# Per-token attention across heads, followed by a gated FP4 feed-forward layer

A Trainium2 kernel in raw Bass, and a series of changes to it. Each change is traced through the code, then its result is given.

The kernel first walks eight blocks of 512 tokens through `attention_blocks`, a software pipeline in which the engines work on blocks `i`, `b` and `c` at once: the tensor engine projects, the vector engine rotates and reduces angles, the scalar engine takes sines and roots, and GpSimd forms differences and products. It then runs 64 feed-forward steps, eight chunks of the hidden width times eight blocks, while the next chunk's FP4 weights are dequantised into the other half of `WB`. The operands of the projections and the feed-forward products are kept as F16 high and low halves, so such a product is three matmuls per K tile, listed in `HALVES`. The working buffers are views that `carve` cuts out of a few SBUF tensors, and one view often reuses the bytes of an earlier phase. Ordering between engines is by explicit semaphores: each counts completed instructions or, by 16, completed DMAs, and `Own` counts the vector engine's own results where it reads them back.

## The inputs

The reference program's inputs, by name, type and shape:

~~~text
L0_attn_hidden_states: float32 [2, 2048, 512]
L0_attn_Wq: float32 [512, 512]
L0_attn_bq: float32 [512]
L0_attn_Wk: float32 [256, 512]
L0_attn_bk: float32 [256]
L0_attn_Wv: float32 [256, 512]
L0_attn_bv: float32 [256]
L0_attn_Wo: float32 [512, 512]
L0_attn_bo: float32 [512]
L0_attn_rand_matrix: float32 [16, 32]
L0_ffn_gate_W_packed: int32 [4096, 256]
L0_ffn_gate_scales: float32 [4096, 16]
L0_ffn_up_W_packed: int32 [4096, 256]
L0_ffn_up_scales: float32 [4096, 16]
L0_ffn_down_W_packed: int32 [512, 2048]
L0_ffn_down_scales: float32 [512, 128]
~~~

## The kernel

This version passes the check below. Parts that the changes do not touch are left out, as marked.

~~~python
from contextlib import ExitStack
import concourse.bass as bass
from concourse import mybir
ALU = mybir.AluOpType
ACT = mybir.ActivationFunctionType
AX = mybir.AxisListType
F32 = mybir.dt.float32
F16 = mybir.dt.float16
I32 = mybir.dt.int32
U16 = mybir.dt.uint16
ds = bass.ds
P = 128
HID = 512
HEADS = 16
KV_HEADS = 8
D = HID // HEADS
E = D // 2
BATCH = 2
SEQ = 2048
TOKENS = BATCH * SEQ
MLP = 4096
TB = 512
BLOCKS = TOKENS // TB
GROUP = HEADS // KV_HEADS
TT = TB // P
TILES = TOKENS // P
KT = HID // P
KVW = KV_HEADS * D
QKV = HID + 2 * KVW
CH = 512
CHUNKS = MLP // CH
NT = CH // P
STEPS = CHUNKS * BLOCKS
AW = (KV_HEADS + HEADS) * E
HH = HEADS // 2
UPB = 2 * TT
WCH = 3 * 2 * CH
UNITS = 8
UC = WCH // UNITS
HALVES = ((0, 0), (0, 1), (1, 0))
W_SCALE = 256.0
O_SCALE = 64.0
X1_SCALE = 1024.0
FFN_SCALE = 256.0
INTER_SCALE = 0.25
FP4_BITS = 2.0 ** 14
LN_EPS = 1e-5
NORM_EPS = 1e-6
TWO_PI_HI = 6.28125
TWO_PI_LO = 0.0019353071795864769
ROUND = 1.5 * 2.0 ** 23
PI_SAFE = 3.1415925
GELU_C = 0.7978845608028654
GELU_A = 0.044715
RSQRT_SEED = float(0x5F3759DF)
C_IDENT = 0
C_ONES4 = C_IDENT + P
C_SIGN = C_ONES4 + 4
C_BIAS = C_SIGN + 1
C_SCALE = C_BIAS + 6
C_END = C_SCALE + 2 * P
JOBS = (("k0", 0), ("k1", 128), ("q0", 256), ("q1", 384), ("q2", 512), ("q3", 640), ("v0", 768), ("v1", 768))
QK = 6
LOAD_ORDER = (2, 3, 0, 1)
JB = 3
class Own:
    def __init__(self, eng, sem, base):
        self.eng, self.sem, self.base, self.n = eng, sem, base, 0
    def signal(self, ins):
        ins.then_inc(self.sem, 1)
        self.n += 1
    def wait(self):
        self.eng.wait_ge(self.sem, self.base + self.n)
    def done(self, ins):
        self.signal(ins)
        self.wait()
def build(nc, xblk, x, wqkv_d, wo_d, r_d, consts_d, bv_d, bo_d, tables_d, codes_d, scales_d, out):
    with ExitStack() as ctx:
        def sb(name, cols, dt=F32):
            return ctx.enter_context(nc.sbuf_tensor(name, [P, cols], dt))
        def sem(name):
            return ctx.enter_context(nc.semaphore(name))
        XB = 2 * KT * TB
        XT = sb("XT", BLOCKS * XB, F16)
        ACC = sb("ACC", TILES * HID)
        WPAR = 2 * 2 * WCH
        WB = sb("WB", 2 * WPAR, F16)
        T2 = sb("T2", 4608)
        DQ = sb("DQ", 2560)
        def carve(t, off, cols, dt=F32):
            size = 2 if t.dtype == F16 else 4
            nbytes = cols * (2 if dt in (F16, U16) else 4)
            v = t[:, off // size:(off + nbytes) // size]
            return v if t.dtype == dt else v.bitcast(dt)
        def xt(i, half, kt, lo=0, n=TB):
            return XT[:, ds(i * XB + ((half * KT + kt) * TB + lo), n)]
        def xt_half(i, half):
            return XT[:, ds(i * XB + half * KT * TB, KT * TB)].rearrange("p (k n) -> p k n", k=KT)
        def acc(i, tt):
            return ACC[:, ds(i * (TT * HID) + tt * HID, HID)]
        def weight(par, m, kt, half, lo, n):
            return WB[:, ds(par + ((kt % 2) * 2 * WCH + half * WCH + (m * 2 + kt // 2) * CH + lo), n)]
        wqkv = carve(WB, 0, 2 * KT * QKV, F16).rearrange("p (h k n) -> p h k n", h=2, k=KT)
# ... lines 104 to 117 left out
        small = carve(T2, 7232, 128)
        oT = carve(T2, 7744, 2 * 2 * KT * P, F16).rearrange("p (b s k n) -> p b s k n", b=2, s=2, k=KT)
        score = carve(T2, 11840, 2 * HH * KV_HEADS).rearrange("p (b n) -> p b n", b=2)
        turns = carve(T2, 12352, AW)
        o = [carve(t, at, TT * HH * D).rearrange("p (h t d) -> p h t d", h=HH, t=TT) for t, at in ((T2, 13888), (ACC, 61440))]
        bo = carve(DQ, 8192, HID)
        gbuf = carve(T2, 0, 2 * TB).rearrange("p (b n) -> p b n", b=2)
        zbuf = carve(T2, 4096, 2 * TB).rearrange("p (b n) -> p b n", b=2)
        inter = carve(T2, 8192, 4 * 2 * TB // 2).bitcast(F16).rearrange("p (s h n) -> p s h n", s=4, h=2)
        stat = carve(T2, 16384, 64)
        raw = carve(DQ, 0, UC, I32)
        scl = carve(DQ, 1536, UC)
        c16 = carve(DQ, 3072, UC, U16)
# ... lines 131 to 137 left out
        def stats(tt):
            return small[:, 16 * tt:16 * tt + 16]
        x1_d = nc.dram_tensor("x1_scratch", (TT, 2 + BLOCKS, P, HID), F32).ap()
        bank = [ctx.enter_context(nc.psum_tensor(f"bank{b}", [P, 512], F32))[:, :] for b in range(8)]
        job, feat, otp, att, trp = bank[0:JB], bank[3:5], bank[5], bank[6], bank[7]
        gate, up, down = bank[0:2], bank[2:4], bank[4:8]
        constants_loaded = sem("constants_loaded")
        wraw_loaded = sem("wraw_loaded")
        wqkv_hi = sem("wqkv_hi")
        wqkv_lo = sem("wqkv_lo")
        prepared = sem("prepared")
        wo_hi = sem("wo_hi")
        wo_lo = sem("wo_lo")
        x_loaded = sem("x_loaded")
        x_hi = sem("x_hi")
        x_lo = sem("x_lo")
        tab_loaded = sem("tab_loaded")
        job_ready = sem("job_ready")
# ... lines 156 to 200 left out
        out_written = sem("out_written")
        own_early = sem("vector_own_early")
        own_late = sem("vector_own_late")
        own_dq = sem("vector_own_dequant")
        own_ffn = sem("vector_own_ffn")
        own_ln = sem("vector_own_layernorm")
        OWN_EARLY, OWN_LATE, OWN_DQ, OWN_FFN, OWN_LN = 6 * TT, UPB, 6, 2 * NT, 20
        block = ctx.enter_context(nc.Block())
        def ge(eng, semaphore, value):
            if not isinstance(value, int) or value > 0:
                eng.wait_ge(semaphore, value)
        def attention_blocks(eng, body):
            body(0, None, None, True)
            body(1, 0, None, True)
            with eng.Fori(2, BLOCKS - 1) as i:
                body(i, i - 1, i - 2, True)
            body(BLOCKS - 1, BLOCKS - 2, BLOCKS - 3, False)
            body(None, BLOCKS - 1, BLOCKS - 2, False)
            body(None, None, BLOCKS - 1, False)
        def in_order(order, first, second, i, b, c):
            for step, n in order:
                at = i if step in first else b if step in second or n < 2 else c
                if at is not None:
                    step(at, n)
        def ffn_steps(eng, body, before_sums=None):
            body(0, False, True, False)
            if before_sums:
                before_sums()
            with eng.Fori(1, STEPS - BLOCKS) as g:
                body(g, True, True, False)
            body(STEPS - BLOCKS, True, False, False)
            with eng.Fori(STEPS - BLOCKS + 1, STEPS) as g:
                body(g, True, False, True)
        @block.sync
        def _(sp):
            sp.dma_start(wraw.rearrange("p k n -> p (k n)"), wqkv_d).then_inc(wraw_loaded, 16)
            sp.dma_start(cst, consts_d).then_inc(constants_loaded, 16)
            sp.dma_start(rdir.rearrange("p c n -> p (c n)"), r_d).then_inc(constants_loaded, 16)
            sp.dma_start(bv, bv_d.partition_broadcast(P)).then_inc(constants_loaded, 16)
            sp.dma_start(bo, bo_d.partition_broadcast(P)).then_inc(constants_loaded, 16)
            sp.dma_start(woraw.rearrange("p k n -> p (k n)"), wo_d).then_inc(constants_loaded, 16)
            def one(blocks, i):
                if isinstance(i, int):
                    return blocks[i]
                return blocks[ds(i, 1)].rearrange("o p n -> (o p) n")
            def load_x(i, shift=0):
                ge(sp, x_lo, i + shift)
                sp.dma_start(xs, one(xblk[shift:], i)).then_inc(x_loaded, 16)
            def load_table(i, shift=0):
                ge(sp, job_used, len(JOBS) * (i + (shift - 1)) + QK)
                sp.dma_start(tab.rearrange("p c n -> p (c n)"), one(tables_d[shift:], i)).then_inc(tab_loaded, 16)
            def load_tile(i, tt):
                sp.dma_start(xtile[:, tt, :], one(x[LOAD_ORDER.index(tt)], i)).then_inc(
                    xtile_loaded[tt], 16)
# ... lines 255 to 258 left out
            def store_x1(b, tt, at):
                sp.wait_ge(tr_ready, b * TT + (tt + 1))
                sp.dma_start(at, xtile[:, tt, :]).then_inc(x1_stored[tt], 16)
            def body(i, b, c, following):
                if following:
                    load_x(i, 1)
                if c is not None:
                    for tt in (2, 3):
                        store_x1(c, tt, one(x1_d[tt], i) if i is not None else x1_d[tt, 2 + c])
                        if b is not None:
                            sp.wait_ge(x1_stored[tt], 16 * (c + 1))
                            load_tile(b, tt)
                if following:
                    load_table(i, 1)
                if b is not None:
                    for tt in (0, 1):
                        store_x1(b, tt, one(x1_d[tt, 1:], i) if i is not None else x1_d[tt, 2 + b])
                        if i is not None:
                            sp.wait_ge(x1_stored[tt], 16 * (b + 1))
                            load_tile(i, tt)
            attention_blocks(sp, body)
            def load_codes(u):
                sp.wait_ge(c16_ready, u)
                sp.dma_start(raw, codes_d[ds(u, 1), :, :].rearrange("o p n -> (o p) n")).then_inc(codes_loaded, 16)
                sp.wait_ge(w32_ready, 2 * u)
                sp.dma_start(scl, scales_d[ds(u, 1), :, :].rearrange("o p n -> (o p) n")).then_inc(scales_loaded, 16)
# ... lines 285 to 303 left out
        def _(pool):
            def split_lo(i):
                pool.wait_ge(x_hi, i + 1)
                nc.gpsimd.tensor_tensor(XT[:, ds(i * XB + KT * TB, KT * TB)], xs, XT[:, ds(i * XB, KT * TB)],
                                        ALU.subtract).then_inc(x_lo, 1)
            def difference(b, u):
                n, tt, half = b * UPB + u, u % TT, u // TT
                ge(pool, score_ready, n - 1)
                at = (b & 1) * (TT * AW) + tt * AW
                q = ang[:, ds(at + (KV_HEADS + half * HH) * E, HH * E)]
                k = ang[:, ds(at, KV_HEADS * E)]
                shape = [P, HH, KV_HEADS, E]
                nc.gpsimd.tensor_tensor(
                    dif[u % 2].rearrange("p (h g e) -> p h g e", h=HH, g=KV_HEADS),
                    q.rearrange("p (h e) -> p h e", e=E).unsqueeze(2).to_broadcast(shape),
                    k.rearrange("p (g e) -> p g e", e=E).unsqueeze(1).to_broadcast(shape),
                    ALU.subtract).then_inc(dif_ready, 1)
            def product(b, u):
                n, tt = b * UPB + u, u % TT
                ge(pool, o_ready, n - 1)
                pool.wait_ge(score_ready, n + 1)
                shape = [P, HH, D, KV_HEADS]
                nc.gpsimd.tensor_tensor(
                    prod[u % 2].rearrange("p (h d g) -> p h d g", h=HH, g=KV_HEADS),
                    score[:, u % 2, :].rearrange("p (h g) -> p h g", g=KV_HEADS).unsqueeze(2).to_broadcast(shape),
                    v[:, tt, :].rearrange("p (g d) -> p d g", d=D).unsqueeze(1).to_broadcast(shape),
                    ALU.mult).then_inc(prod_ready, 1)
            def body(i, b, c, following):
                if b is not None:
                    pool.wait_ge(ang_ready, (b + 1) * TT)
                    difference(b, 0)
                    difference(b, 1)
                    pool.wait_ge(job_used, (b + 1) * len(JOBS))
                    for u in range(UPB):
                        product(b, u)
                        if u + 2 < UPB:
                            difference(b, u + 2)
                        if u == 3 and following:
                            split_lo(i + 1)
                elif following:
                    split_lo(i + 1)
            pool.wait_ge(constants_loaded, 16 * 5)
            pool.wait_ge(wo_lo, KT)
            split_lo(0)
            attention_blocks(pool, body)
            def weight_lo_half(u, nib):
                pool.wait_ge(weight_hi, 2 * u + (nib + 1))
                par = ((u >> 3) & 1) * WPAR
                col = nib * 2 * WCH
                at = par + (u & 7) * UC
                nc.gpsimd.tensor_tensor(WB[:, ds(at + (col + WCH), UC)], w32, WB[:, ds(at + col, UC)],
                                        ALU.subtract).then_inc(weight_lo, 1)
            with pool.Fori(0, UNITS) as u:
                weight_lo_half(u, 0)
                weight_lo_half(u, 1)
            def body(g, add, dequantise, normalise):
                for nt in range(NT):
                    pool.wait_ge(inter_hi, g * NT + (nt + 1))
                    nc.gpsimd.tensor_tensor(inter[:, nt, 1, :], zbuf[:, nt % 2, :], inter[:, nt, 0, :],
                                            ALU.subtract).then_inc(inter_lo, 1)
                    if dequantise and nt >= 2:
                        weight_lo_half(g + UNITS, nt - 2)
            ffn_steps(pool, body)
        @block.scalar
        def _(act):
            for k in range(KT):
                act.wait_ge(wraw_loaded, 16)
                nc.scalar.activation(wqkv[:, 0, k, :], wraw[:, k, :], ACT.Copy, scale=W_SCALE).then_inc(wqkv_hi, 1)
            for k in range(KT):
                act.wait_ge(constants_loaded, 16 * 5)
                nc.scalar.activation(wo[:, 0, k, :], woraw[:, k, :], ACT.Copy, scale=W_SCALE).then_inc(wo_hi, 1)
            act.wait_ge(prepared, 1)
            def square(i, k):
                act.wait_ge(job_ready, i * len(JOBS) + (k + 1))
                ge(act, feat_ready, i * TT)
                nc.scalar.activation(ring[:, k, 2, :], job[k % JB], ACT.Square,
                                     bias=biases[:, k:k + 1]).then_inc(squared, 1)
            def sine(b, u):
                n = b * UPB + (u + 1)
                act.wait_ge(dif_ready, n)
                nc.scalar.activation(dif[u % 2], dif[u % 2], ACT.Sin, scale=0.5).then_inc(sin_ready, 1)
                act.wait_ge(sin_ready, n)
                nc.scalar.activation(dif[u % 2], dif[u % 2], ACT.Square).then_inc(sin2_ready, 1)
            def turned_hi(b, tt):
                t = b * TT + tt
                act.wait_ge(ot_ready, t + 1)
                ge(act, att_ready, t - 1)
                nc.scalar.activation(oT[:, tt % 2, 0, :, :].rearrange("p k n -> p (k n)"), otp, ACT.Copy,
                                     scale=O_SCALE).then_inc(ot_hi, 1)
            def deviation(b, tt):
                act.wait_ge(var_ready, b * TT + (tt + 1))
                nc.scalar.activation(stats(tt)[:, 8:9], stats(tt)[:, 7:8], ACT.Sqrt, bias=ln_eps).then_inc(std_ready, 1)
            def keep_hi(b, tt):
                act.wait_ge(tr_ready, b * TT + (tt + 1))
                nc.scalar.activation(xt_half(b, 0)[:, :, tt * P:tt * P + P],
                                     trp.rearrange("p (k n) -> p k n", k=KT), ACT.Copy,
                                     scale=X1_SCALE).then_inc(x1_hi, 1)
            def root(i, tt):
                act.wait_ge(feat_ready, i * TT + (tt + 1))
                ge(act, feat_used, i * TT + (tt - 1))
                nc.scalar.activation(norms[:, tt % 2, :], feat[tt % 2][:, AW:AW + KV_HEADS + HEADS],
                                     ACT.Sqrt).then_inc(norm_ready, 1)
            def split_hi(i, n=0):
                act.wait_ge(x_loaded, 16 * (i + 1))
                nc.scalar.activation(XT[:, ds(i * XB, KT * TB)], xs, ACT.Copy).then_inc(x_hi, 1)
            def split_next(i, n):
                split_hi(i + 1)
            SCALAR_ORDER = (
# ... lines 412 to 415 left out
                (keep_hi, 1), (sine, 7), (root, 3))
            def body(i, b, c, following):
                order = SCALAR_ORDER if following else [s for s in SCALAR_ORDER if s[0] is not split_next]
                in_order(order, (square, root, split_next), (sine,), i, b, c)
            split_hi(0)
            attention_blocks(act, body)
            def narrow(u):
                act.wait_ge(codes_loaded, 16 * (u + 1))
                act.wait_ge(w32_ready, 2 * u)
                nc.scalar.activation(c16, raw.bitcast(U16).rearrange("p (n two) -> p n two", two=2)[:, :, 0],
                                     ACT.Copy).then_inc(c16_ready, 1)
            def weight_hi_half(u, nib):
                act.wait_ge(w32_ready, 2 * u + (nib + 1))
                at = ((u >> 3) & 1) * WPAR + (u & 7) * UC + nib * 2 * WCH
                nc.scalar.activation(WB[:, ds(at, UC)], w32, ACT.Copy).then_inc(weight_hi, 1)
            act.wait_ge(att_ready, TILES)
            with act.Fori(0, UNITS) as u:
                narrow(u)
                weight_hi_half(u, 0)
                weight_hi_half(u, 1)
            def body(g, add, dequantise, normalise):
                for nt in range(NT):
                    b = nt % 2
                    act.wait_ge(gate_ready, g * NT + (nt + 1))
                    ge(act, inter_ready, g * NT + (nt - 1))
                    ge(act, inter_lo, g * NT + (nt - 1))
                    nc.scalar.activation(gbuf[:, b, :], gate[b], ACT.Copy,
                                         scale=1.0 / (X1_SCALE * FFN_SCALE)).then_inc(gate_copied, 1)
                    nc.scalar.activation(zbuf[:, b, :], gate[b], ACT.Square,
                                         scale=1.0 / (X1_SCALE * FFN_SCALE)).then_inc(gate_squared, 1)
                    act.wait_ge(z_ready, g * NT + (nt + 1))
                    nc.scalar.activation(zbuf[:, b, :], zbuf[:, b, :], ACT.Tanh, scale=GELU_C).then_inc(tanh_ready, 1)
                    act.wait_ge(inter_ready, g * NT + (nt + 1))
                    if not isinstance(g, int) or g > 0:
                        act.wait_ge(down_ready, g * NT * TT + (nt - NT + 1) * TT)
                    nc.scalar.activation(inter[:, nt, 0, :], zbuf[:, b, :], ACT.Copy).then_inc(inter_hi, 1)
                    if dequantise and nt == 1:
                        narrow(g + UNITS)
                    if dequantise and nt >= 2:
                        if nt == 2:
                            act.wait_ge(down_ready, (g >> 3) * (BLOCKS * NT * TT))
                        weight_hi_half(g + UNITS, nt - 2)
            ffn_steps(act, body)
        @block.vector
        def _(dve):
            dve.wait_ge(constants_loaded, 16 * 5)
            nc.vector.memset(ln_eps, LN_EPS * (O_SCALE * W_SCALE) ** 2)
            nc.vector.tensor_scalar(rdir[:, 1, :], rdir[:, 1, :], cst[:, C_SIGN:C_SIGN + 1], None, ALU.mult)
            nc.vector.tensor_scalar(biases, cst[:, C_BIAS:C_BIAS + 6], W_SCALE, None, ALU.mult).then_inc(prepared, 1)
            dve.wait_ge(prepared, 1)
            for k in range(KT):
                dve.wait_ge(wqkv_hi, k + 1)
                nc.vector.scalar_tensor_tensor(wqkv[:, 1, k, :], wraw[:, k, :], W_SCALE, wqkv[:, 0, k, :],
                                               ALU.mult, ALU.subtract).then_inc(wqkv_lo, 1)
            for k in range(KT):
                dve.wait_ge(wo_hi, k + 1)
                nc.vector.scalar_tensor_tensor(wo[:, 1, k, :], woraw[:, k, :], W_SCALE, wo[:, 0, k, :],
                                               ALU.mult, ALU.subtract).then_inc(wo_lo, 1)
            dve.wait_ge(wqkv_lo, KT)
            def rotate(i, k, own):
                if k == 0:
                    dve.wait_ge(tab_loaded, 16 * (i + 1))
                dve.wait_ge(squared, i * QK + (k + 1))
                ge(dve, feat_ready, i * TT)
                for c in range(2):
                    last = nc.vector.scalar_tensor_tensor(ring[:, k, c, :], job[k % JB], biases[:, k:k + 1],
                                                          tab[:, c, :], ALU.add, ALU.mult)
                last.then_inc(job_used, 1)
            def value(i, pair, own):
                k = QK + pair
                dve.wait_ge(job_ready, i * len(JOBS) + (k + 1))
                ge(dve, prod_ready, i * UPB - 2 * (1 - pair))
                nc.vector.scalar_tensor_tensor(
                    v[:, 2 * pair:2 * pair + 2, :], job[k % JB].rearrange("p (t n) -> p t n", t=2), 1.0 / W_SCALE,
                    bv.unsqueeze(1).to_broadcast([P, 2, KVW]), ALU.mult, ALU.add).then_inc(job_used, 1)
            def normalise(i, tt, own):
                dve.wait_ge(norm_ready, i * TT + (tt + 1))
                r = norms[:, tt % 2, :]
                own.done(nc.vector.tensor_scalar(r, r, NORM_EPS * W_SCALE, None, ALU.max))
                own.done(nc.vector.reciprocal(r, r))
                if tt == 0:
                    ge(dve, dif_ready, (i - 1) * UPB)
                mine = ang[:, ds((i & 1) * (TT * AW) + tt * AW, AW)]
                nc.vector.tensor_tensor(
                    mine.rearrange("p (h e) -> p h e", e=E),
                    feat[tt % 2][:, 0:AW].rearrange("p (h e) -> p h e", e=E),
                    r.unsqueeze(2).to_broadcast([P, KV_HEADS + HEADS, E]), ALU.mult).then_inc(feat_used, 1)
                dve.wait_ge(feat_used, i * TT + (tt + 1))
                own.done(nc.vector.tensor_scalar(turns, mine, 1.0 / (2.0 * 3.141592653589793), ROUND, ALU.mult, ALU.add))
                own.done(nc.vector.tensor_scalar(turns, turns, ROUND, None, ALU.subtract))
                for part in (TWO_PI_HI, TWO_PI_LO):
                    own.done(nc.vector.scalar_tensor_tensor(mine, turns, -part, mine, ALU.mult, ALU.add))
                nc.vector.tensor_scalar(mine, mine, PI_SAFE, -PI_SAFE, ALU.min, ALU.max).then_inc(ang_ready, 1)
            def scores(b, u, own):
                n = b * UPB + u
                dve.wait_ge(sin2_ready, n + 1)
                ge(dve, prod_ready, n - 1)
                own.done(nc.vector.tensor_reduce(score[:, u % 2, :], dif[u % 2].rearrange("p (n e) -> p n e", e=E),
                                                 AX.X, ALU.add))
                nc.vector.tensor_scalar(score[:, u % 2, :], score[:, u % 2, :], -2.0 * GROUP / D, GROUP * E / D,
                                        ALU.mult, ALU.add).then_inc(score_ready, 1)
            def sum_heads(b, u, own):
                n, tt, half = b * UPB + u, u % TT, u // TT
                dve.wait_ge(prod_ready, n + 1)
                ge(dve, ot_ready, b * TT - 2 * (1 - half))
                nc.vector.tensor_reduce(o[half][:, :, tt, :],
                                        prod[u % 2].rearrange("p (h d g) -> p h d g", h=HH, g=KV_HEADS),
                                        AX.X, ALU.add).then_inc(o_ready, 1)
            def turned_lo(b, tt, own):
                dve.wait_ge(ot_hi, b * TT + (tt + 1))
                nc.vector.scalar_tensor_tensor(oT[:, tt % 2, 1, :, :].rearrange("p k n -> p (k n)"), otp, O_SCALE,
                                               oT[:, tt % 2, 0, :, :].rearrange("p k n -> p (k n)"),
                                               ALU.mult, ALU.subtract).then_inc(ot_lo, 1)
            def moments(b, tt, own):
                t1 = b * TT + (tt + 1)
                dve.wait_ge(att_ready, t1)
                nc.vector.bn_stats(stats(tt)[:, 0:6], att).then_inc(moments_taken, 1)
                dve.wait_ge(moments_taken, t1)
                nc.vector.memset(scratch, 0.0)
                nc.vector.bn_aggr(stats(tt)[:, 6:8], stats(tt)[:, 0:6]).then_inc(var_ready, 1)
            def first_norm(b, tt, own):
                dve.wait_ge(std_ready, b * TT + (tt + 1))
                nc.vector.reciprocal(stats(tt)[:, 9:10], stats(tt)[:, 8:9]).then_inc(inverse_ready, 1)
                dve.wait_ge(inverse_ready, b * TT + (tt + 1))
                nc.vector.tensor_scalar(xtile[:, tt, :], att, stats(tt)[:, 6:7], stats(tt)[:, 9:10],
                                        ALU.subtract, ALU.mult).then_inc(x1_ready, 1)
            def keep_lo(b, tt, own):
                dve.wait_ge(x1_hi, b * TT + (tt + 1))
                nc.vector.scalar_tensor_tensor(
                    xt_half(b, 1)[:, :, tt * P:tt * P + P], trp.rearrange("p (k n) -> p k n", k=KT), X1_SCALE,
                    xt_half(b, 0)[:, :, tt * P:tt * P + P], ALU.mult, ALU.subtract).then_inc(x1_lo, 1)
            VECTOR_ORDER = (
                (scores, 0), (turned_lo, 2), (rotate, 0), (rotate, 1), (scores, 1), (moments, 2),
# ... lines 549 to 554 left out
                (sum_heads, 7), (value, 1))
            def body(i, b, c, following):
                early = Own(dve, own_early, 0 if i is None else i * OWN_EARLY)
                late = Own(dve, own_late, 0 if b is None else b * OWN_LATE)
                for step, n in VECTOR_ORDER:
                    if step in (rotate, value, normalise):
                        if i is not None:
                            step(i, n, early)
                    elif step in (scores, sum_heads) or n < 2:
                        if b is not None:
                            step(b, n, late)
                    elif c is not None:
                        step(c, n, late)
                assert i is None or early.n == OWN_EARLY
                assert b is None or late.n == OWN_LATE
            attention_blocks(dve, body)
            def scaled(u, nib, own):
                if nib == 0:
                    dve.wait_ge(c16_ready, u + 1)
                dve.wait_ge(w32_ready, 2 * u + nib)
                shift = 9 - 4 * nib
                own.done(nc.vector.tensor_scalar(mag, c16, shift, 0x0E00, ALU.logical_shift_left, ALU.bitwise_and))
                own.done(nc.vector.tensor_scalar(sgn, c16, shift + 3, 0x8000, ALU.logical_shift_left, ALU.bitwise_and))
                own.done(nc.vector.tensor_tensor(mag, mag, sgn, ALU.bitwise_or))
                dve.wait_ge(scales_loaded, 16 * (u + 1))
                dve.wait_ge(weight_lo, 2 * u + nib)
                nc.vector.scalar_tensor_tensor(w32, mag.bitcast(F16), FP4_BITS * FFN_SCALE, scl,
                                               ALU.mult, ALU.mult).then_inc(w32_ready, 1)
            with dve.Fori(0, UNITS) as u:
                own = Own(dve, own_dq, u * OWN_DQ)
                scaled(u, 0, own)
                scaled(u, 1, own)
            def add_down(g, last):
                for tt in range(TT):
                    dve.wait_ge(down_ready, g * NT * TT + ((NT - 1) * TT + tt + 1))
                    if last:
                        dve.wait_ge(out_written, ((g - (STEPS - BLOCKS)) * TT) * 16)
                    nc.vector.scalar_tensor_tensor(total[:, tt, :] if last else acc(g & (BLOCKS - 1), tt),
                                                   down[tt], 1.0 / (INTER_SCALE * FFN_SCALE),
                                                   acc(g & (BLOCKS - 1), tt), ALU.mult, ALU.add).then_inc(down_added, 1)
            def second_norm(g):
                own = Own(dve, own_ln, (g - (STEPS - BLOCKS)) * OWN_LN)
                dve.wait_ge(down_added, (g + 1) * TT)
                for tt in range(TT):
                    own.done(nc.vector.bn_stats(stat[:, 6 * tt:6 * tt + 6], total[:, tt, :]))
                nc.vector.memset(stat[:, 44:45], 0.0)
                for tt in range(TT):
                    ins = nc.vector.bn_aggr(stat[:, 24 + 2 * tt:26 + 2 * tt], stat[:, 6 * tt:6 * tt + 6])
                    own.signal(ins)
                own.wait()
                var = stat[:, 24:32].rearrange("p (t two) -> p t two", two=2)[:, :, 1]
                ve, y, t = stat[:, 32:36], stat[:, 36:40], stat[:, 40:44]
                own.done(nc.vector.tensor_scalar(ve, var, LN_EPS, None, ALU.add))
                own.done(nc.vector.tensor_scalar(t.bitcast(I32), ve.bitcast(I32), 1, None, ALU.logical_shift_right))
                own.done(nc.vector.tensor_scalar(y.bitcast(I32), t.bitcast(I32), -1.0, RSQRT_SEED, ALU.mult, ALU.add))
# ... lines 610 to 613 left out
                for tt in range(TT):
                    nc.vector.tensor_scalar(total[:, tt, :], total[:, tt, :], stat[:, 24 + 2 * tt:25 + 2 * tt], y[:, tt:tt + 1],
                                            ALU.subtract, ALU.mult).then_inc(out_ready, 1)
                assert own.n == OWN_LN
            def body(g, add, dequantise, normalise):
                own = Own(dve, own_ffn, g * OWN_FFN)
                own_d = Own(dve, own_dq, (g + UNITS) * OWN_DQ)
                for nt in range(NT):
                    b = nt % 2
                    s1 = g * NT + (nt + 1)
                    dve.wait_ge(gate_squared, s1)
                    own.done(nc.vector.tensor_scalar(zbuf[:, b, :], zbuf[:, b, :], GELU_A, 1.0, ALU.mult, ALU.add))
                    nc.vector.tensor_tensor(zbuf[:, b, :], zbuf[:, b, :], gbuf[:, b, :], ALU.mult).then_inc(z_ready, 1)
                    dve.wait_ge(tanh_ready, s1)
                    own.done(nc.vector.scalar_tensor_tensor(gbuf[:, b, :], zbuf[:, b, :], 1.0, gbuf[:, b, :],
                                                            ALU.add, ALU.mult))
                    dve.wait_ge(up_ready, s1)
                    nc.vector.scalar_tensor_tensor(zbuf[:, b, :], up[b], 0.5 * INTER_SCALE / (X1_SCALE * FFN_SCALE),
                                                   gbuf[:, b, :], ALU.mult, ALU.mult).then_inc(inter_ready, 1)
                    if add and nt == 1:
                        add_down(g - 1, normalise)
                    if dequantise and nt in (1, 2):
                        scaled(g + UNITS, nt - 1, own_d)
                    if normalise and nt == 2:
                        second_norm(g - 1)
                assert own.n == OWN_FFN
            ffn_steps(dve, body, lambda: dve.wait_ge(acc_loaded, 16 * BLOCKS))
            add_down(STEPS - 1, True)
            second_norm(STEPS - 1)
        @block.tensor
        def _(pe):
            pe.wait_ge(prepared, 1)
            pe.wait_ge(wqkv_lo, KT)
            def free(i, k):
                ge(pe, job_used, i * len(JOBS) + ((k - JB + 1) if k >= JB else (-1, 0, -2)[k]))
            def project(i, k):
                _, col = JOBS[k]
                if k == 0:
                    pe.wait_ge(x_lo, i + 1)
                free(i, k)
                for kt in range(KT):
                    for a, b in HALVES:
                        last = nc.tensor.matmul(job[k % JB], wqkv[:, a, kt, col:col + P], xt(i, b, kt),
                                                start=(kt == 0 and a + b == 0), stop=(kt == KT - 1 and a == 1))
                last.then_inc(job_ready, 1)
            def project_v(i, pair):
                k = QK + pair
                _, col = JOBS[k]
                free(i, k)
                for t in range(2):
                    for kt in range(KT):
                        for a, b in HALVES:
                            last = nc.tensor.matmul(job[k % JB][:, t * KVW:(t + 1) * KVW],
                                                    xt(i, a, kt, (2 * pair + t) * P, P), wqkv[:, b, kt, col:col + KVW],
                                                    start=(kt == 0 and a + b == 0), stop=(kt == KT - 1 and a == 1))
                last.then_inc(job_ready, 1)
# ... lines 670 to 682 left out
            def turn_o(b, tt):
                t = b * TT + tt
                pe.wait_ge(o_ready, b * UPB + TT * (1 + tt // 2))
                ge(pe, ot_lo, t)
                for h in range(KT):
                    last = nc.tensor.transpose(
                        otp.rearrange("p (k h j) -> p k h j", k=KT, h=KT)[:, :, h, :],
                        o[tt // 2][:, tt % 2 * KT + h, :, :].rearrange("p t d -> p (t d)"), ident)
                last.then_inc(ot_ready, 1)
            def project_o(b, tt):
                t = b * TT + tt
                pe.wait_ge(ot_lo, t + 1)
                ge(pe, x1_ready, t)
                for kt in range(KT):
                    for a, h in HALVES:
                        nc.tensor.matmul(att, oT[:, tt % 2, a, kt, :], wo[:, h, kt, :],
                                         start=(kt == 0 and a + h == 0), stop=False)
                nc.tensor.matmul(att, cst[0:1, C_SCALE + P:C_END], bo[0:1, :], start=False, stop=False)
                pe.wait_ge(xtile_loaded[tt], 16 * (b + 1))
                nc.tensor.matmul(att, cst[:, C_SCALE:C_SCALE + P], xtile[:, tt, :],
                                 start=False, stop=True).then_inc(att_ready, 1)
            def turn_x1(b, tt):
                t = b * TT + tt
                pe.wait_ge(x1_ready, t + 1)
                ge(pe, x1_lo, t)
                for kt in range(KT):
                    lo = (kt // 2) * 2 * P + kt % 2
                    last = nc.tensor.transpose(trp[:, kt * P:(kt + 1) * P], xtile[:, tt, lo:lo + 2 * P - 1:2], ident)
                last.then_inc(tr_ready, 1)
            TENSOR_ORDER = (
# ... lines 713 to 715 left out
                (project_o, 1), (project_v, 0), (directions, 2), (turn_x1, 1), (directions, 3), (project_v, 1))
            def body(i, b, c, following):
                in_order(TENSOR_ORDER, (project, project_v, directions), (), i, b, c)
            attention_blocks(pe, body)
            pe.wait_ge(x1_lo, TILES)
            pe.wait_ge(feat_used, TILES)
            def hidden(ps, m, nt, par, b):
                for kt in range(KT):
                    for a, h in HALVES:
                        last = nc.tensor.matmul(ps, weight(par, m, kt, a, nt * P, P), xt(b, h, kt),
                                                start=(kt == 0 and a + h == 0), stop=(kt == KT - 1 and a == 1))
                return last
            def down_product(g, nt):
                b = g & (BLOCKS - 1)
                par = ((g >> 3) & 1) * WPAR
                pe.wait_ge(inter_lo, g * NT + (nt + 1))
                for tt in range(TT):
                    if nt == 0:
                        ge(pe, down_added, g * TT + (tt - TT + 1))
                    for a, h in HALVES:
                        last = nc.tensor.matmul(down[tt], inter[:, nt, a, tt * P:(tt + 1) * P],
                                                weight(par, 2, nt, h, 0, HID),
                                                start=(nt == 0 and a + h == 0), stop=(nt == NT - 1 and a == 1))
                    last.then_inc(down_ready, 1)
            def body(g, add, dequantise, normalise):
                b = g & (BLOCKS - 1)
                par = ((g >> 3) & 1) * WPAR
                pe.wait_ge(weight_lo, ((g >> 3) + 1) * (2 * UNITS))
                for nt in range(NT):
                    s = g * NT + nt
                    ge(pe, gate_squared, s - 1)
                    hidden(gate[nt % 2], 0, nt, par, b).then_inc(gate_ready, 1)
                    ge(pe, inter_ready, s - 1)
                    hidden(up[nt % 2], 1, nt, par, b).then_inc(up_ready, 1)
                    if nt >= 2:
                        down_product(g, nt - 2)
                    elif add:
                        down_product(g - 1, nt + 2)
# ... lines 754 to 756 left out
QUARTERS = BLOCKS // BATCH
ROWS_PH = SEQ // HEADS
ROW_SHAPE = (BATCH, TT, HEADS // TT, QUARTERS, ROWS_PH // QUARTERS, HID)
def by_token(a):
    n = a.shape[-1]
    return a.reshape(-1, TB // 16, 4, TT, n).transpose(0, 3, 2, 1, 4).reshape(-1, TB, n)
def host_constants():
    import numpy as np
    c = np.zeros((P, C_END), np.float32)
    c[:, C_IDENT:C_IDENT + P] = np.eye(P, dtype=np.float32)
    for h in range(4):
        c[D * h:D * h + D, C_ONES4 + h] = 1.0
    c[:, C_SCALE:C_SCALE + P] = np.eye(P, dtype=np.float32) * (O_SCALE * W_SCALE)
    c[:, C_SCALE + P:C_END] = O_SCALE * W_SCALE
    c[:, C_SIGN] = np.where(np.arange(P) % D < E, 1.0, -1.0)
    inv = np.float32(1.0) / np.power(np.float32(10000.0), np.arange(0, D, 2, dtype=np.float32) / np.float32(D))
    freqs = np.arange(SEQ, dtype=np.float32)[:, None] * inv.astype(np.float32)[None, :]
    emb = np.concatenate([freqs, freqs], axis=-1).astype(np.float64)
    emb = by_token(emb)
    tab = np.stack([np.cos(emb), np.sin(emb)]).astype(np.float32)
    tab = np.tile(tab.transpose(1, 3, 0, 2), (1, 4, 1, 1)).reshape(-1, P, 2 * TB)
    return c, np.concatenate([tab] * BATCH)
def kernel(**inputs):
# ... lines 780 to 816 left out
    args = [nc.dram_tensor(k, val.shape, mybir.dt.from_np(val.dtype), kind="ExternalInput").ap()
            for k, val in arrays.items()]
    out = nc.dram_tensor("out", (TOKENS, HID), F32, kind="ExternalOutput").ap()
# ... lines 820 to 824 left out
~~~

## The check

Each version is built for the chip and then run in the instruction-level simulator with its race detector on. The run must end, and the outputs must be finite and agree with the reference within bounds. A version can fail by a data race (a PSUM bank conflict among them), a semaphore race, a deadlock, NaN or inf, wrong values, a read of memory that it has not written, or a refusal by the build. The simulator fills memory that was never written with NaN and refuses most reads of bytes that still belong to an earlier tile.

## Change 1, to the kernel above

~~~diff
--- before.py
+++ after.py
@@ -66,13 +66,13 @@
 class Own:
     def __init__(self, eng, sem, base):
         self.eng, self.sem, self.base, self.n = eng, sem, base, 0
-    def signal(self, ins):
+    def tick(self, ins):
         ins.then_inc(self.sem, 1)
         self.n += 1
     def wait(self):
         self.eng.wait_ge(self.sem, self.base + self.n)
     def done(self, ins):
-        self.signal(ins)
+        self.tick(ins)
         self.wait()
 def build(nc, xblk, x, wqkv_d, wo_d, r_d, consts_d, bv_d, bo_d, tables_d, codes_d, scales_d, out):
     with ExitStack() as ctx:
@@ -222,6 +222,10 @@
                 at = i if step in first else b if step in second or n < 2 else c
                 if at is not None:
                     step(at, n)
+        def first_chunk(eng, unit):
+            unit(0)
+            with eng.Fori(1, UNITS) as u:
+                unit(u)
         def ffn_steps(eng, body, before_sums=None):
             body(0, False, True, False)
             if before_sums:
@@ -229,7 +233,8 @@
             with eng.Fori(1, STEPS - BLOCKS) as g:
                 body(g, True, True, False)
             body(STEPS - BLOCKS, True, False, False)
-            with eng.Fori(STEPS - BLOCKS + 1, STEPS) as g:
+            body(STEPS - BLOCKS + 1, True, False, True)
+            with eng.Fori(STEPS - BLOCKS + 2, STEPS) as g:
                 body(g, True, False, True)
         @block.sync
         def _(sp):
@@ -353,9 +358,7 @@
                 at = par + (u & 7) * UC
                 nc.gpsimd.tensor_tensor(WB[:, ds(at + (col + WCH), UC)], w32, WB[:, ds(at + col, UC)],
                                         ALU.subtract).then_inc(weight_lo, 1)
-            with pool.Fori(0, UNITS) as u:
-                weight_lo_half(u, 0)
-                weight_lo_half(u, 1)
+            first_chunk(pool, lambda u: (weight_lo_half(u, 0), weight_lo_half(u, 1)))
             def body(g, add, dequantise, normalise):
                 for nt in range(NT):
                     pool.wait_ge(inter_hi, g * NT + (nt + 1))
@@ -421,7 +424,7 @@
             attention_blocks(act, body)
             def narrow(u):
                 act.wait_ge(codes_loaded, 16 * (u + 1))
-                act.wait_ge(w32_ready, 2 * u)
+                ge(act, w32_ready, 2 * u)
                 nc.scalar.activation(c16, raw.bitcast(U16).rearrange("p (n two) -> p n two", two=2)[:, :, 0],
                                      ACT.Copy).then_inc(c16_ready, 1)
             def weight_hi_half(u, nib):
@@ -429,10 +432,7 @@
                 at = ((u >> 3) & 1) * WPAR + (u & 7) * UC + nib * 2 * WCH
                 nc.scalar.activation(WB[:, ds(at, UC)], w32, ACT.Copy).then_inc(weight_hi, 1)
             act.wait_ge(att_ready, TILES)
-            with act.Fori(0, UNITS) as u:
-                narrow(u)
-                weight_hi_half(u, 0)
-                weight_hi_half(u, 1)
+            first_chunk(act, lambda u: (narrow(u), weight_hi_half(u, 0), weight_hi_half(u, 1)))
             def body(g, add, dequantise, normalise):
                 for nt in range(NT):
                     b = nt % 2
@@ -453,7 +453,7 @@
                         narrow(g + UNITS)
                     if dequantise and nt >= 2:
                         if nt == 2:
-                            act.wait_ge(down_ready, (g >> 3) * (BLOCKS * NT * TT))
+                            ge(act, down_ready, g * (NT * TT))
                         weight_hi_half(g + UNITS, nt - 2)
             ffn_steps(act, body)
         @block.vector
@@ -571,24 +571,25 @@
             def scaled(u, nib, own):
                 if nib == 0:
                     dve.wait_ge(c16_ready, u + 1)
-                dve.wait_ge(w32_ready, 2 * u + nib)
+                ge(dve, w32_ready, 2 * u + nib)
                 shift = 9 - 4 * nib
                 own.done(nc.vector.tensor_scalar(mag, c16, shift, 0x0E00, ALU.logical_shift_left, ALU.bitwise_and))
                 own.done(nc.vector.tensor_scalar(sgn, c16, shift + 3, 0x8000, ALU.logical_shift_left, ALU.bitwise_and))
                 own.done(nc.vector.tensor_tensor(mag, mag, sgn, ALU.bitwise_or))
                 dve.wait_ge(scales_loaded, 16 * (u + 1))
-                dve.wait_ge(weight_lo, 2 * u + nib)
+                ge(dve, weight_lo, 2 * u + nib)
                 nc.vector.scalar_tensor_tensor(w32, mag.bitcast(F16), FP4_BITS * FFN_SCALE, scl,
                                                ALU.mult, ALU.mult).then_inc(w32_ready, 1)
-            with dve.Fori(0, UNITS) as u:
+            def dequantise(u):
                 own = Own(dve, own_dq, u * OWN_DQ)
                 scaled(u, 0, own)
                 scaled(u, 1, own)
+            first_chunk(dve, dequantise)
             def add_down(g, last):
                 for tt in range(TT):
                     dve.wait_ge(down_ready, g * NT * TT + ((NT - 1) * TT + tt + 1))
                     if last:
-                        dve.wait_ge(out_written, ((g - (STEPS - BLOCKS)) * TT) * 16)
+                        ge(dve, out_written, ((g - (STEPS - BLOCKS)) * TT) * 16)
                     nc.vector.scalar_tensor_tensor(total[:, tt, :] if last else acc(g & (BLOCKS - 1), tt),
                                                    down[tt], 1.0 / (INTER_SCALE * FFN_SCALE),
                                                    acc(g & (BLOCKS - 1), tt), ALU.mult, ALU.add).then_inc(down_added, 1)
@@ -600,7 +601,7 @@
                 nc.vector.memset(stat[:, 44:45], 0.0)
                 for tt in range(TT):
                     ins = nc.vector.bn_aggr(stat[:, 24 + 2 * tt:26 + 2 * tt], stat[:, 6 * tt:6 * tt + 6])
-                    own.signal(ins)
+                    own.tick(ins)
                 own.wait()
                 var = stat[:, 24:32].rearrange("p (t two) -> p t two", two=2)[:, :, 1]
                 ve, y, t = stat[:, 32:36], stat[:, 36:40], stat[:, 40:44]
~~~

The change renames `Own.signal` to `tick`, peels unit 0 of the first dequantisation through `first_chunk`, peels one more step in `ffn_steps`, makes several waits skip constant zero, and has the scalar engine wait for `down_ready` at `g * (NT * TT)`. Two things are to be checked: whether `down_ready` can reach that count before `weight_hi_half` overwrites `WB`, and whether the peeled calls run every unit and step exactly once.

On the tensor queue, `down_product(g - 1, nt + 2)` is issued at `nt` 0 and 1, before the gate product of `nt` 2. Each call raises `down_ready` by `TT` = 4, so steps 0 to g − 1 supply g × 16. The scalar engine reaches `ge(act, down_ready, g * (NT * TT))` after waiting for `gate_ready` at `g * NT + 3`. The Trainium skill's TensorE page says matmuls complete in program order, so that gate product implies the count, and no circle forms. `weight_hi_half(g + UNITS, nt - 2)` overwrites the half last read by chunk (g >> 3) − 1, whose products end at 128 × (g >> 3), at most 16g. At g = 0 the replaced threshold was also 0.

`first_chunk` runs unit 0, then 1 to 7. `ffn_steps` runs 0, 1–55, 56, 57 and 58–63: 64 steps. For unit 0, `2 * u` and, at `nib` 0, `2 * u + nib` are constant zero, which any count meets, so `ge` may omit them. Step 57 calls `add_down(56, True)`, whose `out_written` threshold is likewise 0. `Own` bases still follow `u * OWN_DQ`, and `done` and `second_norm` both call `tick`.

Verdict: it passes the check.

Result: the version passed the check.

## Change 2, to the kernel above

~~~diff
--- before.py
+++ after.py
@@ -571,16 +571,16 @@
             def scaled(u, nib, own):
                 if nib == 0:
                     dve.wait_ge(c16_ready, u + 1)
-                dve.wait_ge(w32_ready, 2 * u + nib)
+                ge(dve, w32_ready, 2 * u + nib)
                 shift = 9 - 4 * nib
                 own.done(nc.vector.tensor_scalar(mag, c16, shift, 0x0E00, ALU.logical_shift_left, ALU.bitwise_and))
                 own.done(nc.vector.tensor_scalar(sgn, c16, shift + 3, 0x8000, ALU.logical_shift_left, ALU.bitwise_and))
                 own.done(nc.vector.tensor_tensor(mag, mag, sgn, ALU.bitwise_or))
                 dve.wait_ge(scales_loaded, 16 * (u + 1))
-                dve.wait_ge(weight_lo, 2 * u + nib)
+                ge(dve, weight_lo, 2 * u + nib)
                 nc.vector.scalar_tensor_tensor(w32, mag.bitcast(F16), FP4_BITS * FFN_SCALE, scl,
                                                ALU.mult, ALU.mult).then_inc(w32_ready, 1)
-            with dve.Fori(0, UNITS) as u:
+            def dequantise(u):
                 own = Own(dve, own_dq, u * OWN_DQ)
                 scaled(u, 0, own)
                 scaled(u, 1, own)
~~~

The change replaces two `dve.wait_ge` calls in `scaled` by `ge` and turns the vector block's loop `with dve.Fori(0, UNITS) as u:` into a function `dequantise(u)`. Two things are to be checked: whether the waits kept by `ge` still order writes to `w32` after its readers, and whether the vector engine still raises `w32_ready` for the first `UNITS` units.

`w32` is read by the scalar engine in `weight_hi_half` and by GpSimd in `weight_lo_half`. GpSimd reads after `weight_hi` at `2 * u + (nib + 1)`, so `weight_lo` at `2 * u + nib` tells the vector engine that both readers of the previous half are done. `ge` emits every threshold that is a register expression or a positive integer. The vector `body` uses `g + UNITS`, so its thresholds start at 16 and both waits stay.

The former loop body now belongs to `def dequantise(u):`, and the next statement is `def add_down(g, last):`. In the vector `body`, `dequantise` is a boolean parameter. Units 0 to 7 therefore never run `scaled`, and `w32_ready` stays 0.

The scalar loop passes `narrow(0)` and parks in `weight_hi_half(0, 0)`, which needs 1. GpSimd then lacks `weight_hi` at 1, so `weight_lo` stays 0. The tensor engine needs `weight_lo` at 16 before any gate product. The vector engine, in `body(0, ...)`, needs `gate_squared` at 1, which the scalar engine issues only after its loop. Every engine in the circle waits on the next.

Verdict: it deadlocks.

Result: the version deadlocked.

~~~text
DeadlockException: Deadlock detected!
simulate(): machine quiescent with 43 timeline(s) still parked — deadlock:
  core 0 I-1298: parked on SemWait { wait: SyncWait { sync_type: semaphore, id: 148, ant_name: Some("w32_ready"), wait_mode: sem_ge_reg, wait_value: None, wait_reg: Some("Activation_tmp_1294") }, receive_overhead_ns: 4 }
  core 0 I-228: parked on SemWait { wait: SyncWait { sync_type: semaphore, id: 148, ant_name: Some("w32_ready"), wait_mode: sem_ge_reg, wait_value: None, wait_reg: Some("SP_tmp_225") }, receive_overhead_ns: 0 }
  core 0 I-2648: parked on SemWait { wait: SyncWait { sync_type: semaphore, id: 153, ant_name: Some("gate_squared"), wait_mode: sem_ge_imm, wait_value: Some(1), wait_reg: None }, receive_overhead_ns: 7 }
[cut]
~~~

## Change 3, on top of change 1

~~~diff
--- before.py
+++ after.py
@@ -40,16 +40,16 @@
 HALVES = ((0, 0), (0, 1), (1, 0))
 W_SCALE = 256.0
 O_SCALE = 64.0
+BO_SCALE = 128.0
 X1_SCALE = 1024.0
 FFN_SCALE = 256.0
 INTER_SCALE = 0.25
 FP4_BITS = 2.0 ** 14
 LN_EPS = 1e-5
 NORM_EPS = 1e-6
-TWO_PI_HI = 6.28125
-TWO_PI_LO = 0.0019353071795864769
+TWO_PI = 6.283185307179586
+HALF_TURN = 3.1415925
 ROUND = 1.5 * 2.0 ** 23
-PI_SAFE = 3.1415925
 GELU_C = 0.7978845608028654
 GELU_A = 0.044715
 RSQRT_SEED = float(0x5F3759DF)
@@ -58,7 +58,7 @@
 C_SIGN = C_ONES4 + 4
 C_BIAS = C_SIGN + 1
 C_SCALE = C_BIAS + 6
-C_END = C_SCALE + 2 * P
+C_END = C_SCALE + P
 JOBS = (("k0", 0), ("k1", 128), ("q0", 256), ("q1", 384), ("q2", 512), ("q3", 640), ("v0", 768), ("v1", 768))
 QK = 6
 LOAD_ORDER = (2, 3, 0, 1)
@@ -85,7 +85,7 @@
         ACC = sb("ACC", TILES * HID)
         WPAR = 2 * 2 * WCH
         WB = sb("WB", 2 * WPAR, F16)
-        T2 = sb("T2", 4608)
+        T2 = sb("T2", 5088)
         DQ = sb("DQ", 2560)
         def carve(t, off, cols, dt=F32):
             size = 2 if t.dtype == F16 else 4
@@ -121,6 +121,7 @@
         turns = carve(T2, 12352, AW)
         o = [carve(t, at, TT * HH * D).rearrange("p (h t d) -> p h t d", h=HH, t=TT) for t, at in ((T2, 13888), (ACC, 61440))]
         bo = carve(DQ, 8192, HID)
+        bo_halves = carve(T2, 17984, 2 * HID + P, F16)
         gbuf = carve(T2, 0, 2 * TB).rearrange("p (b n) -> p b n", b=2)
         zbuf = carve(T2, 4096, 2 * TB).rearrange("p (b n) -> p b n", b=2)
         inter = carve(T2, 8192, 4 * 2 * TB // 2).bitcast(F16).rearrange("p (s h n) -> p s h n", s=4, h=2)
@@ -146,6 +147,7 @@
         wqkv_hi = sem("wqkv_hi")
         wqkv_lo = sem("wqkv_lo")
         prepared = sem("prepared")
+        bo_hi = sem("bo_hi")
         wo_hi = sem("wo_hi")
         wo_lo = sem("wo_lo")
         x_loaded = sem("x_loaded")
@@ -204,7 +206,7 @@
         own_dq = sem("vector_own_dequant")
         own_ffn = sem("vector_own_ffn")
         own_ln = sem("vector_own_layernorm")
-        OWN_EARLY, OWN_LATE, OWN_DQ, OWN_FFN, OWN_LN = 6 * TT, UPB, 6, 2 * NT, 20
+        OWN_EARLY, OWN_LATE, OWN_DQ, OWN_FFN, OWN_LN = 3 * TT, UPB, 6, 2 * NT, 20
         block = ctx.enter_context(nc.Block())
         def ge(eng, semaphore, value):
             if not isinstance(value, int) or value > 0:
@@ -384,7 +386,7 @@
             def sine(b, u):
                 n = b * UPB + (u + 1)
                 act.wait_ge(dif_ready, n)
-                nc.scalar.activation(dif[u % 2], dif[u % 2], ACT.Sin, scale=0.5).then_inc(sin_ready, 1)
+                nc.scalar.activation(dif[u % 2], dif[u % 2], ACT.Sin, scale=HALF_TURN).then_inc(sin_ready, 1)
                 act.wait_ge(sin_ready, n)
                 nc.scalar.activation(dif[u % 2], dif[u % 2], ACT.Square).then_inc(sin2_ready, 1)
             def turned_hi(b, tt):
@@ -501,11 +503,8 @@
                     feat[tt % 2][:, 0:AW].rearrange("p (h e) -> p h e", e=E),
                     r.unsqueeze(2).to_broadcast([P, KV_HEADS + HEADS, E]), ALU.mult).then_inc(feat_used, 1)
                 dve.wait_ge(feat_used, i * TT + (tt + 1))
-                own.done(nc.vector.tensor_scalar(turns, mine, 1.0 / (2.0 * 3.141592653589793), ROUND, ALU.mult, ALU.add))
-                own.done(nc.vector.tensor_scalar(turns, turns, ROUND, None, ALU.subtract))
-                for part in (TWO_PI_HI, TWO_PI_LO):
-                    own.done(nc.vector.scalar_tensor_tensor(mine, turns, -part, mine, ALU.mult, ALU.add))
-                nc.vector.tensor_scalar(mine, mine, PI_SAFE, -PI_SAFE, ALU.min, ALU.max).then_inc(ang_ready, 1)
+                own.done(nc.vector.tensor_scalar(turns, mine, ROUND, None, ALU.add))
+                nc.vector.scalar_tensor_tensor(mine, turns, ROUND, mine, ALU.subtract, ALU.subtract).then_inc(ang_ready, 1)
             def scores(b, u, own):
                 n = b * UPB + u
                 dve.wait_ge(sin2_ready, n + 1)
@@ -698,7 +697,9 @@
                     for a, h in HALVES:
                         nc.tensor.matmul(att, oT[:, tt % 2, a, kt, :], wo[:, h, kt, :],
                                          start=(kt == 0 and a + h == 0), stop=False)
-                nc.tensor.matmul(att, cst[0:1, C_SCALE + P:C_END], bo[0:1, :], start=False, stop=False)
+                for half in range(2):
+                    nc.tensor.matmul(att, bo_halves[0:1, 2 * HID:], bo_halves[0:1, half * HID:(half + 1) * HID],
+                                     start=False, stop=False)
                 pe.wait_ge(xtile_loaded[tt], 16 * (b + 1))
                 nc.tensor.matmul(att, cst[:, C_SCALE:C_SCALE + P], xtile[:, tt, :],
                                  start=False, stop=True).then_inc(att_ready, 1)
@@ -768,7 +769,6 @@
     for h in range(4):
         c[D * h:D * h + D, C_ONES4 + h] = 1.0
     c[:, C_SCALE:C_SCALE + P] = np.eye(P, dtype=np.float32) * (O_SCALE * W_SCALE)
-    c[:, C_SCALE + P:C_END] = O_SCALE * W_SCALE
     c[:, C_SIGN] = np.where(np.arange(P) % D < E, 1.0, -1.0)
     inv = np.float32(1.0) / np.power(np.float32(10000.0), np.arange(0, D, 2, dtype=np.float32) / np.float32(D))
     freqs = np.arange(SEQ, dtype=np.float32)[:, None] * inv.astype(np.float32)[None, :]
~~~

The change shortens the angle reduction in `normalise`, scales `sine` by `HALF_TURN`, lowers `OWN_EARLY`, and has `project_o` add the bias through two matmuls on `bo_halves` instead of `cst` and `bo`. Two things are to be checked: whether `mine` holds angles in turns when `ROUND` is added, and whether `bo_halves` is filled with the scaled bias halves and their multiplier before `project_o` reads it.

`mine` is the feature times `r`, where `r` is the reciprocal of `max(norm, NORM_EPS * W_SCALE)`. The version it starts from multiplied `mine` by 1/(2π) before adding `ROUND`, so `mine` is in radians. The diff adds `ROUND` directly and leaves the line that computes `r` alone; `TWO_PI` is defined but applied to nothing in the diff. Whole radians are removed as if they were turns, and `sine` then multiplies by `HALF_TURN`, almost π, so the scores are wrong. That would show only when finished outputs are compared.

`bo_halves` covers bytes 17,984 to 20,288 of `T2`. `T2` used to end at 4608 × 4 = 18,432, so earlier views cannot reach beyond that. The multiplier, columns 1024 to 1151, lies at 20,032 to 20,288, wholly in the added part. The diff introduces the name, and its only accesses are the two matmul reads in `project_o`; `bo_hi` is declared without an increment. The first `project_o` call therefore reads never-written bytes of `T2`, during attention, before any output exists. Whatever those bytes held would enter `att` as the bias.

Verdict: it reads memory that it has not written, or goes out of bounds.

Result: the version read memory that it had not written, or went out of bounds.

~~~text
RuntimeError: Attempt to read data for sbuf tensor T2 (id: 9) accessed memory that's uninitialized
~~~
